# A change to a kernel

A Trainium2 kernel in raw Bass. Each change is traced through the code before it is run; then its result is given, and at the end why.

## The inputs

From the reference program:

~~~python
kernel_name = 'mk_cond_seq_d2_seqx_r4_5a461b'
~~~

The reference program's inputs, by name, type and shape:

~~~text
x: float32 [2, 1024, 256]
itok_B_0_7: int32 [2]
condB_safetyscore: float32 [2]
L0_cond_Wi: float32 [8, 256, 1024]
L0_cond_bi: float32 [8, 1024]
L0_cond_Wo: float32 [8, 1024, 256]
L0_cond_bo: float32 [8, 256]
L0_cond_gamma: float32 [8, 256]
L0_cond_beta: float32 [8, 256]
L1_cond_U: float32 [256, 32]
L1_cond_V: float32 [256, 32]
L1_cond_safety_bias: float32 [256]
L1_cond_gate_w1: float32 [64, 256]
L1_cond_gate_b1: float32 [64]
L1_cond_gate_w2: float32 [1, 64]
L1_cond_gate_b2: float32 [1]
L1_cond_resp_w: float32 [256, 32]
L1_cond_resp_b: float32 [256]
~~~

## The kernel

This version passes the check below. Parts that the changes do not touch are left out, as marked.

~~~python
from contextlib import ExitStack
import concourse.bass as bass
from concourse import mybir
P = 128
F32 = mybir.dt.float32
F32R = mybir.dt.float32r
I32 = mybir.dt.int32
ALU = mybir.AluOpType
ACT = mybir.ActivationFunctionType
AX_X = mybir.AxisListType.X
B, S, H = 2, 1024, 256
E, F = 8, 1024
R = 32
GH = 64
BT = 512
NB = B * S // BT
BPS = NB // B
TB = BT // P
TPS = S // P
NT = B * TPS
KH = H // P
NI = F // P
WC = 4
UPB = 3
GROUPS = tuple((b * TB, TB) for b in range(NB - 1)) + ((NT - 4, 2), (NT - 2, 2))
PROJ_ORDER = (0, 1, 3, 2, 4)
RESP_ORDER = (0, 2, 4, 6, NT - 4, NT - 8, NT - 6, NT - 2)
LN_EPS = 1e-12
GS_EPS = 1e-8
def cond_seq_kernel(nc, x, itok, score, Wi, bi, Wo, bo, gamma, beta, U, V, safety_bias,
                    gate_w1, gate_b1, gate_w2, gate_b2, resp_w, resp_b, out):
    x_v = x.rearrange("b (n p) h -> p (b n) h", p=P)
# ... lines 33 to 36 left out
    with ExitStack() as ctx:
        def sb(name, shape, dt=F32):
            return ctx.enter_context(nc.sbuf_tensor(name, shape, dt))
        def bank(name):
            return ctx.enter_context(nc.psum_tensor(name, [P, 512], F32))
        def sem(name):
            return ctx.enter_context(nc.semaphore(name))
        xr = sb("xr", [P, NT, H])
        xT_hi = sb("xT_hi", [P, 2, KH, BT], F32R)
        xT_lo = sb("xT_lo", [P, 2, KH, BT], F32R)
        wi_raw = sb("wi_raw", [P, KH, F])
        wo_raw = sb("wo_raw", [P, NI, H])
        wi_hi = sb("wi_hi", [P, B, KH, F], F32R)
        wi_lo = sb("wi_lo", [P, B, KH, F], F32R)
        wo_hi = sb("wo_hi", [P, B, NI, H], F32R)
# ... lines 52 to 62 left out
        bi_sb = sb("bi_sb", [B * NI, P])
# ... lines 64 to 73 left out
        ident = sb("ident", [P, P])
# ... lines 75 to 78 left out
        UV = sb("UV", [P, 2, KH, R])
        rw = sb("rw", [P, KH, R])
        UT = sb("UT", [R, H])
        rwT = sb("rwT", [R, H])
        mask = sb("mask", [2 * R, R])
        eye2 = sb("eye2", [2 * R, R])
        gram = sb("gram", [2 * R, R])
        gs = sb("gs", [2 * R, 2 * R])
        gs_row = sb("gs_row", [2 * R, 2, 2 * R])
        gs_n = sb("gs_n", [2 * R, R])
        gs_ne = sb("gs_ne", [2 * R, R])
# ... lines 90 to 93 left out
        gs_d = sb("gs_d", [2 * R, R])
        gs_dn = sb("gs_dn", [2 * R, 1])
        gs_rn = sb("gs_rn", [2 * R, 1])
        Ln = sb("Ln", [2 * R, R])
        LnT = sb("LnT", [2 * R, R])
# ... lines 99 to 125 left out
        dn = [bank(f"dn{i}") for i in range(2)]
        tp = [bank(f"tp{i}") for i in range(2)]
        misc = bank("misc")
        unit_bank = [up[0], up[1], up[2], tp[0], tp[1], misc, up[0], up[1]]
        idx_in = sem("idx_in")
        x_in = [sem(f"x_in{i}") for i in range(NB)]
        wi_in = [sem(f"wi_in{i}") for i in range(WC + 1)]
        wo_in = [sem(f"wo_in{i}") for i in range(B)]
        bi_in = sem("bi_in")
        bo_in = sem("bo_in")
        rows_in = [sem(f"rows_in{i}") for i in range(B)]
        uv_in = sem("uv_in")
# ... lines 138 to 142 left out
        gram_pe = sem("gram_pe")
        setup_pe = sem("setup_pe")
# ... lines 145 to 150 left out
        tx_hi = sem("tx_hi")
        tx_lo = sem("tx_lo")
        th_done = sem("th_done")
        th_out = sem("th_out")
        wi0_hi = sem("wi0_hi")
        wi0_lo = sem("wi0_lo")
        wo0_hi = sem("wo0_hi")
        wo0_lo = sem("wo0_lo")
        w1_hi = sem("w1_hi")
        wi1_lo = sem("wi1_lo")
        wo1_lo = sem("wo1_lo")
        up_done = sem("up_done")
        gelu_done = sem("gelu_done")
# ... lines 164 to 180 left out
        norms_in = sem("norms_in")
        norm_done = sem("norm_done")
        alg_pe = sem("alg_pe")
        alg_dve = sem("alg_dve")
# ... lines 185 to 199 left out
        block = ctx.enter_context(nc.Block())
        WCUT = F // WC
        KCUT = NI // WC
        resp_banks = [up[2], misc, up[2], misc, up[2], dn[0], dn[1], tp[1]]
        POOL_PAIR = len(RESP_ORDER) - 2
        sum_banks = [tp[1], dn[1]]
        WARM = 9
        ACT_STATS = (NB - 1) * TB
        GS_UNITS = ((0, 2, 4, 7), (1, 3, 5, 7), (1, 3, 5, 7), (0, 2, 4, 6))
        gs_places = [(0, "start", 0)]
        for blk in range(NB):
            gs_places += [(blk, "up", it) for it in GS_UNITS[blk]]
            gs_places += [(blk, "turn", 0)] + [(blk, "down", t) for t in range(TB)]
        gs_at = {place: i for i, place in enumerate(gs_places) if i < R}
        def wi_cut(t, b, c):
            return t[:, b, :, c * WCUT:(c + 1) * WCUT]
        def wo_cut(t, b, c):
            return t[:, b, c * KCUT:(c + 1) * KCUT, :]
        @block.sync
        def _(sp):
            sp.dma_start(idx[:], itok.rearrange("(a n) -> a n", a=1)).then_inc(idx_in, 16)
            sp.dma_start(xr[:, 0:TB, :], x_v[:, 0:TB, :]).then_inc(x_in[0], 16)
            sp.dma_start(UV[:, 0, :, :], U.rearrange("(k p) r -> p k r", p=P)).then_inc(uv_in, 16)
            sp.wait_ge(idx_in, 16)
            e = [sp.value_load(idx[0:1, 0:1], min_val=0, max_val=E - 1)]
            def wi_of(b):
                return Wi_rows[bass.ds(e[b] * H, H), :].rearrange("(k p) i -> p k i", p=P)
            def wo_of(b):
                return Wo_rows[bass.ds(e[b] * F, F), :].rearrange("(k p) h -> p k h", p=P)
            def rows_of(b):
                for j, src in enumerate((gamma, beta)):
                    sp.dma_start(gb[:, b, j, :],
                                 src[bass.ds(e[b], 1), :].to_broadcast([P, H])).then_inc(rows_in[b], 16)
            for c in range(WC):
                cut = slice(c * WCUT, (c + 1) * WCUT)
                sp.dma_start(wi_raw[:, :, cut], wi_of(0)[:, :, cut]).then_inc(wi_in[c], 16)
                if c == 0:
                    e += [sp.value_load(idx[0:1, b:b + 1], min_val=0, max_val=E - 1) for b in range(1, B)]
                    for b in range(B):
                        sp.dma_start(bi_sb[b * NI:(b + 1) * NI, :],
                                     bi_rows[bass.ds(e[b] * NI, NI), :]).then_inc(bi_in, 16)
            sp.dma_start(wo_raw[:], wo_of(0)).then_inc(wo_in[0], 16)
            for b in range(B):
                sp.dma_start(bo2[:, b, :], bo[bass.ds(e[b], 1), :].to_broadcast([2, H])).then_inc(bo_in, 16)
            rows_of(0)
            sp.dma_start(xr[:, TB:2 * TB, :], x_v[:, TB:2 * TB, :]).then_inc(x_in[1], 16)
            sp.dma_start(w1_sb[:], gate_w1).then_inc(gate_in, 16)
            sp.dma_start(b1c[:], gate_b1.rearrange("(n a) -> n a", a=1)).then_inc(gate_in, 16)
            sp.dma_start(w2c[:], gate_w2.rearrange("a n -> n a")).then_inc(gate_in, 16)
            sp.dma_start(b2c[:], gate_b2.rearrange("(a n) -> a n", a=1).to_broadcast([P, 1])).then_inc(gate_in, 16)
            sp.dma_start(sc_sb[:], score.rearrange("(a n) -> a n", a=1).to_broadcast([P, B])).then_inc(gate_in, 16)
            sp.dma_start(rw[:], resp_w.rearrange("(k p) r -> p k r", p=P)).then_inc(rw_in, 16)
            rows_of(1)
            sp.wait_ge(consts, 3)
            for j, src in enumerate((resp_b, safety_bias, resp_b, safety_bias)):
                sp.dma_start(bias_raw[96 + j:97 + j, :],
                             src.rearrange("(a n) -> a n", a=1)).then_inc(bias_in, 16)
            sp.wait_ge(wi0_hi, WC)
            sp.wait_ge(wi0_lo, WC)
            sp.dma_start(wi_raw[:], wi_of(1)).then_inc(wi_in[WC], 16)
            for i in range(2, NB):
                sp.dma_start(xr[:, i * TB:(i + 1) * TB, :],
                             x_v[:, i * TB:(i + 1) * TB, :]).then_inc(x_in[i], 16)
            sp.wait_ge(wo0_hi, WC)
            sp.wait_ge(wo0_lo, WC)
            sp.dma_start(wo_raw[:], wo_of(1)).then_inc(wo_in[1], 16)
            for j, d in enumerate(RESP_ORDER):
                if j == POOL_PAIR:
                    sp.wait_ge(fin_pool, 1)
                else:
                    sp.wait_ge(fin_dve, j + 1 - (j > POOL_PAIR))
                sp.dma_start(out_v[:, d:d + 2, :], xr[:, d:d + 2, :]).then_inc(out_done, 16)
            n = 16 * len(RESP_ORDER)
            sp.wait_ge(out_done, n)
        @block.gpsimd
        def _(pool):
            g = nc.gpsimd
            count = {}
            def finish(ins, done=pool_seq):
                count[done.name] = count.get(done.name, 0) + 1
                ins.then_inc(done, 1)
                pool.wait_ge(done, count[done.name])
            finish(g.memset(ident[:], 0.0))
            finish(g.affine_select(out=ident[:], in_=ident[:], compare_op=ALU.not_equal, fill=1.0, base=0,
                                   pattern=[[-1, P]], channel_multiplier=1), consts)
            finish(g.memset(below[:], 1.0))
            finish(g.affine_select(out=below[:], in_=below[:], compare_op=ALU.is_gt, fill=0.0, base=0,
                                   pattern=[[-1, P]], channel_multiplier=1), consts)
            finish(g.memset(half_pos[:], 0.5))
            finish(g.memset(ones[:], 1.0))
            finish(g.memset(half_neg[:], -0.5))
            finish(g.memset(neg_two[:], -2.0))
            finish(g.memset(bias_raw[:], 0.0), consts)
            finish(g.memset(bo_mov[:].bitcast(F32), 0.0))
            finish(g.memset(bo_sta[:].bitcast(F32), 0.0), consts)
            def gs_factor(i):
                pool.wait_ge(row_done, i + 1)
                d = gs_row[:, i % 2, i:i + 1]
                last = i == R - 1
                finish(g.tensor_tensor(gs_n[:, i:i + 1], d, half_pos[0:2 * R, :], ALU.pow))
                finish(g.tensor_scalar(gs_ne[:, i:i + 1], gs_n[:, i:i + 1], GS_EPS, None, ALU.add),
                       norms_in if last else pool_seq)
                if not last:
                    finish(g.tensor_tensor(gs_f[:, i:i + 1], gs_ne[:, i:i + 1], neg_two[0:2 * R, :],
                                           ALU.pow), f_done)
            def inv_std(d):
                pool.wait_ge(stat_done, d + 1)
                finish(g.tensor_tensor(rstd[:, d:d + 1], ve[:, d:d + 1], half_neg[:], ALU.pow), rstd_done)
            def gs_next(blk, phase, n):
                i = gs_at.get((blk, phase, n), R)
                if i + 1 < R:
                    gs_factor(i + 1)
            gs_factor(0)
            gs_next(0, "start", 0)
            for blk in range(NB):
                for it in range(NI):
                    gs_next(blk, "up", it)
                    if blk >= 1 and it == 0:
                        inv_std(blk * TB - 1)
                gs_next(blk, "turn", 0)
                for t in range(TB):
                    gs_next(blk, "down", t)
                    if t < TB - 1 or blk == NB - 1:
                        inv_std(blk * TB + t)
            d = RESP_ORDER[POOL_PAIR]
            pool.wait_ge(fin_act, 1)
            finish(g.tensor_tensor(xr[:, d:d + 2, :], scaled[:], xr[:, d:d + 2, :], ALU.add), fin_pool)
        @block.scalar
        def _(act):
            act.wait_ge(consts, 1)
            nc.scalar.activation(act_t[:, 0:1], ident[:, 0:1], ACT.Gelu)
            act.dma_start(UV[:, 1, :, :], V.rearrange("(k p) r -> p k r", p=P)).then_inc(uv_in, 16)
            def tx_evac(blk, k):
                act.wait_ge(tx_done, KH * blk + k + 1)
                nc.scalar.activation(xT_hi[:, blk % 2, k, :], tp[k][:], ACT.Copy).then_inc(tx_hi, 1)
            def th_evac(g):
                d, n = GROUPS[g]
                blk, t = divmod(d, TB)
                o = hsT[:, blk, :, t * P:(t + n) * P]
                if g == len(GROUPS) - 1:
                    act.wait_ge(th_done, KH * g + 1)
                    nc.scalar.activation(o, tp[0][:, 0:KH * n * P].rearrange("p (k t) -> p k t", k=KH),
                                         ACT.Copy).then_inc(th_out, 1)
                    return
                for k in range(KH):
                    act.wait_ge(th_done, KH * g + k + 1)
                    nc.scalar.activation(o[:, k, :], tp[k][:, 0:n * P], ACT.Copy,
                                         accum_out=hs_sum[:, g, k:k + 1]).then_inc(th_out, 1)
            def gelu(u):
                blk, it = divmod(u, NI)
                b = blk // BPS
                act.wait_ge(up_done, u + 1)
                bias = biT[:, b * NI + it:b * NI + it + 1]
                nc.scalar.activation(h_hi[:, it, :], unit_bank[it][:], ACT.Gelu, bias=bias)\
                  .then_inc(gelu_done, 1)
                nc.scalar.activation(unit_bank[it][:], unit_bank[it][:], ACT.Gelu, bias=bias)\
                  .then_inc(hf_done, 1)
            def w1_part(n):
                m, c = divmod(n, WC)
                if m == 0:
                    act.wait_ge(wi_in[WC], 16)
                    o, raw = wi_cut(wi_hi, 1, c), wi_raw[:, :, c * WCUT:(c + 1) * WCUT]
                else:
                    act.wait_ge(wo_in[1], 16)
                    o, raw = wo_cut(wo_hi, 1, c), wo_raw[:, c * KCUT:(c + 1) * KCUT, :]
                nc.scalar.activation(o, raw, ACT.Copy).then_inc(w1_hi, 1)
            def proj_hi(j):
                d, n = GROUPS[PROJ_ORDER[j]]
                act.wait_ge(pj_done, j + 1)
                nc.scalar.activation(proj[0:96, d * P:(d + n) * P], up[j % 2][0:96, 0:n * P],
                                     ACT.Copy).then_inc(pj_hi, 1)
            def gate_relu(b):
                act.wait_ge(z_done, 2 * b + 1)
                nc.scalar.activation(h1[:, b:b + 1], misc[0:GH, 4:5], ACT.Relu, bias=b1c[:],
                                     scale=1.0 / S).then_inc(g_act, 1)
            def gate_tanh(b):
                act.wait_ge(z_done, 2 * b + 2)
                nc.scalar.activation(act_t[:, b:b + 1], misc[:, 8:9], ACT.Tanh, bias=b2h[:],
                                     scale=0.5).then_inc(g_act, 1)
            def w0_part(c):
                act.wait_ge(wi_in[c], 16)
                nc.scalar.activation(wi_cut(wi_hi, 0, c), wi_raw[:, :, c * WCUT:(c + 1) * WCUT],
                                     ACT.Copy).then_inc(wi0_hi, 1)
            def squares(d):
                act.wait_ge(r_done, d + 1)
                nc.scalar.activation(neg_mu[:, d:d + 1], r_sum[:, d:d + 1], ACT.Copy,
                                     scale=-1.0 / H).then_inc(mu_done, 1)
                act.wait_ge(mu_done, d + 1)
                nc.scalar.activation(sq[:], xr[:, d, :], ACT.Square, bias=neg_mu[:, d:d + 1],
                                     accum_out=sq_sum[:, d:d + 1]).then_inc(sq_done, 1)
            tx_evac(0, 0)
            w0_part(0)
            tx_evac(0, 1)
            w0_part(1)
            act.wait_ge(setup_pe, 1)
            nc.scalar.activation(biT[:], misc[:, 0:B * NI], ACT.Copy).then_inc(setup_act, 1)
            w0_part(2)
            act.wait_ge(setup_act, 1)
            for blk in range(NB):
                if blk >= 1:
                    squares(blk * TB - 1)
                for it in range(NI):
                    gelu(blk * NI + it)
# ... lines 403 to 410 left out
                if blk == 0:
                    act.wait_ge(gate_in, 80)
                    nc.scalar.activation(mod_t[:], sc_sb[:], ACT.Tanh, scale=0.5).then_inc(gate_act, 1)
                    act.wait_ge(setup_pe, 2)
                    nc.scalar.activation(w1T[:].rearrange("p k n -> p (k n)"), misc[:, 0:KH * GH],
                                         ACT.Copy).then_inc(setup_act, 1)
                    squares(0)
                    act.wait_ge(setup_pe, 3)
                    nc.scalar.activation(UT[:], misc[0:R, 0:H], ACT.Copy)
                    nc.scalar.activation(rwT[:], misc[0:R, H:2 * H], ACT.Copy).then_inc(setup_act, 1)
# ... lines 421 to 456 left out
        def _(dve):
            v = nc.vector
            seq = [0]
            def link(ins):
                seq[0] += 1
                ins.then_inc(dve_seq, 1)
                dve.wait_ge(dve_seq, seq[0])
            def tx_rest(blk, k):
                dve.wait_ge(tx_hi, KH * blk + k + 1)
                v.tensor_tensor(xT_lo[:, blk % 2, k, :], tp[k][:],
                                xT_hi[:, blk % 2, k, :].bitcast(F32), ALU.subtract).then_inc(tx_lo, 1)
            def wi_rest(b, c, done):
                v.tensor_tensor(wi_cut(wi_lo, b, c), wi_raw[:, :, c * WCUT:(c + 1) * WCUT],
                                wi_cut(wi_hi, b, c).bitcast(F32), ALU.subtract).then_inc(done, 1)
            def wo_rest(b, c, done):
                v.tensor_tensor(wo_cut(wo_lo, b, c), wo_raw[:, c * KCUT:(c + 1) * KCUT, :],
                                wo_cut(wo_hi, b, c).bitcast(F32), ALU.subtract).then_inc(done, 1)
            def w1_rest(n):
                m, c = divmod(n, WC)
                dve.wait_ge(w1_hi, n + 1)
                (wi_rest, wo_rest)[m](1, c, (wi1_lo, wo1_lo)[m])
            def gs_spread(i):
                if i < R:
                    if i > 0:
                        dve.wait_ge(gsu_done, i)
                    v.stream_shuffle(gs_row[:, i % 2, i:], gs[:, i:], [i] * R).then_inc(row_done, 1)
            def gs_outer(i):
                if i + 1 < R:
                    dve.wait_ge(row_done, i + 1)
                    v.tensor_scalar(gs_t[:], gs_row[:, i % 2, i + 1:R + i + 1], gs[:, i:i + 1],
                                    mask[:, i:i + 1], ALU.mult, ALU.mult).then_inc(key_done, 1)
            def gs_eliminate(i):
                if i + 1 < R:
                    cols = slice(i + 1, R + i + 1)
                    dve.wait_ge(f_done, i + 1)
                    dve.wait_ge(key_done, i + 1)
                    v.scalar_tensor_tensor(out=gs[:, cols], in0=gs_t[:],
                                           scalar=gs_f[:, i:i + 1], in1=gs[:, cols],
                                           op0=ALU.mult, op1=ALU.subtract, reverse1=True)\
                     .then_inc(gsu_done, 1)
            def gs_step(i):
                gs_eliminate(i)
                gs_spread(i + 1)
                gs_outer(i + 1)
            def bo_split():
                dve.wait_ge(bo_in, 16 * B)
                dve.wait_ge(consts, 4)
                v.tensor_copy(bo_sta[0:2, :], bo_sgn[:].to_broadcast([2, P]))
                link(v.tensor_copy(bo_hi2[:], bo2[:]))
                v.scalar_tensor_tensor(out=bo_mov[0:2, :, :], in0=bo2[:], scalar=ident[0:2, 1:2],
                                       in1=bo_hi2[:].bitcast(F32), op0=ALU.mult, op1=ALU.subtract,
                                       reverse1=True).then_inc(bo_done, 1)
            def h_low(u):
                dve.wait_ge(hf_done, u + 1)
                v.tensor_tensor(h_lo[:, u % NI, :], unit_bank[u % NI][:],
                                h_hi[:, u % NI, :].bitcast(F32), ALU.subtract).then_inc(hlo_done, 1)
            def ln_sum(d):
                dve.wait_ge(down_done, d + 1)
                if d < ACT_STATS:
                    v.scalar_tensor_tensor(out=xr[:, d, :], in0=dn[d % 2][:, 0:H], scalar=ones[:],
                                           in1=xr[:, d, :], op0=ALU.mult, op1=ALU.add,
                                           accum_out=r_sum[:, d:d + 1]).then_inc(r_done, 1)
                else:
                    v.tensor_tensor(xr[:, d, :], dn[d % 2][:, 0:H], xr[:, d, :], ALU.add).then_inc(r_done, 1)
            def ln_partial(d):
                dve.wait_ge(r_done, d + 1)
                v.bn_stats(bn6[:, d, :], xr[:, d, :]).then_inc(bn_done, 1)
            def ln_moments(d):
                dve.wait_ge(bn_done, d - ACT_STATS + 1)
                v.bn_aggr(mv[:, d, :], bn6[:, d, :]).then_inc(mv_done, 1)
            def ln_guard(d):
                if d < ACT_STATS:
                    dve.wait_ge(sq_done, d + 1)
                    v.tensor_scalar(ve[:, d:d + 1], sq_sum[:, d:d + 1], 1.0 / H, LN_EPS,
                                    ALU.mult, ALU.add).then_inc(stat_done, 1)
                else:
                    dve.wait_ge(mv_done, d - ACT_STATS + 1)
                    v.tensor_scalar(ve[:, d:d + 1], mv[:, d, 1:2], LN_EPS, None, ALU.add)\
                     .then_inc(stat_done, 1)
            def ln_gamma(d):
                if d % TPS == 0:
                    dve.wait_ge(rows_in[d // TPS], 32)
                if d < ACT_STATS:
                    dve.wait_ge(sq_done, d + 1)
                    mu, center = neg_mu[:, d:d + 1], ALU.add
                else:
                    dve.wait_ge(mv_done, d - ACT_STATS + 1)
                    mu, center = mv[:, d, 0:1], ALU.subtract
                v.scalar_tensor_tensor(out=xr[:, d, :], in0=xr[:, d, :], scalar=mu,
                                       in1=gb[:, d // TPS, 0, :], op0=center, op1=ALU.mult)\
                 .then_inc(y_done, 1)
            def ln_beta(d):
                dve.wait_ge(y_done, d + 1)
                dve.wait_ge(rstd_done, d + 1)
                v.scalar_tensor_tensor(out=xr[:, d, :], in0=xr[:, d, :], scalar=rstd[:, d:d + 1],
                                       in1=gb[:, d // TPS, 1, :], op0=ALU.mult, op1=ALU.add)\
                 .then_inc(hs_done, 1)
            def proj_rest(j):
                d, n = GROUPS[PROJ_ORDER[j]]
                o = proj[64:96, d * P:(d + n) * P]
                dve.wait_ge(pj_hi, j + 1)
                v.tensor_tensor(o, up[j % 2][64:96, 0:n * P], o.bitcast(F32), ALU.subtract)\
                 .then_inc(pj_lo, 1)
            def gate_strength(b):
                dve.wait_ge(g_act, 2 * b + 2)
                link(v.tensor_scalar(act_s[:, b:b + 1], act_t[:, b:b + 1], 0.5, 0.5, ALU.mult, ALU.add))
                v.tensor_tensor(strength[:, b:b + 1], act_s[:, b:b + 1], mod_s[:, b:b + 1], ALU.mult)\
                 .then_inc(str_done, 1)
                dve.wait_ge(str_done, b + 1)
            def final(j):
                d = RESP_ORDER[j]
                dve.wait_ge(fin_pe, j + 1)
                tiles = xr[:, d:d + 2, :].rearrange("p t h -> p (t h)")
                v.scalar_tensor_tensor(out=tiles, in0=resp_banks[j][:],
                                       scalar=strength[:, d // TPS:d // TPS + 1], in1=tiles,
                                       op0=ALU.mult, op1=ALU.add).then_inc(fin_dve, 1)
            dve.wait_ge(consts, 2)
            for q in range(2):
# ... lines 575 to 577 left out
                v.tensor_copy(gs[rows, R:2 * R], ident[rows, rows])
            link(v.tensor_tensor(row_t[96:P, 0:1], ident[96:P, 96:97], ident[96:P, 97:98], ALU.add))
            link(v.tensor_tensor(row_m[96:P, :], ident[96:P, 98:99], ident[96:P, 99:100], ALU.add))
            v.tensor_tensor(row_w[96:P, :], row_t[96:P, 0:1], row_m[96:P, :], ALU.subtract)\
             .then_inc(weights_done, 1)
            v.tensor_scalar(bo_sgn[:], ident[0:2, 1:2], -2.0, 1.0, ALU.mult, ALU.add)
            dve.wait_ge(gram_pe, 1)
            v.tensor_copy(gram[:], dn[0][0:2 * R, 0:R])
            link(v.tensor_copy(gs[:, 0:R], dn[0][0:2 * R, 0:R]))
            gs_spread(0)
            gs_outer(0)
            tx_rest(0, 0)
            dve.wait_ge(wi0_hi, 1)
            wi_rest(0, 0, wi0_lo)
            tx_rest(0, 1)
            gs_step(0)
            for c in (1, 2):
                dve.wait_ge(wi0_hi, c + 1)
                wi_rest(0, c, wi0_lo)
            for blk in range(NB):
                for it in range(NI):
                    u = blk * NI + it
                    if blk == 0 and 2 <= it < 2 + WC:
                        if it == 2:
                            dve.wait_ge(wo_in[0], 16)
                        c = it - 2
                        v.tensor_copy(wo_cut(wo_hi, 0, c), wo_raw[:, c * KCUT:(c + 1) * KCUT, :])\
                         .then_inc(wo0_hi, 1)
                    h_low(u)
                    if blk == 0 and it == 1:
                        bo_split()
                    if blk == 0 and it + 3 < WC:
                        dve.wait_ge(wi0_hi, it + 4)
                        wi_rest(0, it + 3, wi0_lo)
                    if blk == 0 and it >= NI - 2:
                        for c in (2 * (it - NI + 2), 2 * (it - NI + 2) + 1):
                            dve.wait_ge(wo0_hi, c + 1)
                            wo_rest(0, c, wo0_lo)
                    if (blk, "up", it) in gs_at:
                        gs_step(gs_at[blk, "up", it])
                    if blk >= 1 and it == 0:
                        ln_guard(blk * TB - 1)
                        ln_gamma(blk * TB - 1)
                    if blk >= 1 and it == 1:
                        ln_beta(blk * TB - 1)
                    if 1 <= blk <= BPS and it == 2:
                        w1_rest(blk * WC - 1)
                    if blk == NB - 1 and it == NI - 2:
                        dve.wait_ge(norms_in, 1)
                        v.tensor_tensor(gs_d[:], gs_ne[:], eye2[:], ALU.mult).then_inc(norm_done, 1)
                    if blk == NB - 1 and it == NI - 1:
                        dve.wait_ge(norm_done, 1)
                        v.reduce_sum(gs_dn[:], gs_d[:], axis=AX_X).then_inc(norm_done, 1)
                        dve.wait_ge(norm_done, 2)
                        v.reciprocal(gs_rn[:], gs_dn[:]).then_inc(norm_done, 1)
                        dve.wait_ge(norm_done, 3)
                        v.tensor_scalar(Ln[:], gs[:, R:2 * R], gs_rn[:], None, ALU.mult)\
                         .then_inc(norm_done, 1)
                        dve.wait_ge(norm_done, 4)
                        v.transpose(LnT[:], Ln[:]).then_inc(alg_dve, 1)
                if blk + 1 < NB:
                    for k in range(KH):
                        tx_rest(blk + 1, k)
                if (blk, "turn", 0) in gs_at:
                    gs_step(gs_at[blk, "turn", 0])
                for t in range(TB):
                    d = blk * TB + t
                    step = gs_at.get((blk, "down", t), R)
                    if blk == 3 and t == 0:
                        dve.wait_ge(alg_pe, 1)
                        v.tensor_copy(gw_sb[R:2 * R, :], up[2][R:2 * R, 0:R])
                        v.tensor_copy(uo_top[:], misc[0:R, 0:R]).then_inc(alg_dve, 1)
                        uo = misc[:, 0:KH * R].rearrange("p (k r) -> p k r", k=KH)
                        for k in range(KH):
                            last = v.tensor_copy(urep[:, k, :, :],
                                                 uo[:, k, :].unsqueeze(1).to_broadcast([P, 3, R]))
                        last.then_inc(alg_dve, 1)
                    if blk == 3 and t == 1:
                        dve.wait_ge(alg_pe, 2)
                        v.tensor_copy(vtv[:], up[2][0:R, 0:R].unsqueeze(1).to_broadcast([R, 3, R]))
                        v.tensor_copy(ur[:], misc[0:R, 0:H]).then_inc(alg_dve, 1)
                        dve.wait_ge(alg_pe, 3)
                        link(v.tensor_copy(g_hi[0:96, :], misc[0:96, 0:H]))
# ... lines 661 to 693 left out
                if blk == 0:
                    dve.wait_ge(gate_act, 1)
                    v.tensor_scalar(b2h[:], b2c[:], 0.5, None, ALU.mult)
                    v.tensor_copy(w2rep[:], w2c[:].to_broadcast([GH, P]))
                    v.tensor_scalar(mod_s[:], mod_t[:], 0.5, 0.5, ALU.mult, ALU.add).then_inc(gate_dve, 1)
                if blk == 2:
                    gate_strength(0)
            dve.wait_ge(sum_pe, 1)
            for k in range(KH):
                v.tensor_copy(hs_sum[:, len(GROUPS) - 1, k:k + 1], sum_banks[k][:, 0:1]).then_inc(sum_dve, 1)
            proj_rest(3)
            gate_strength(1)
# ... lines 706 to 709 left out
        @block.tensor
        def _(pe):
            def keep_warm(n):
                for _ in range(n):
                    nc.tensor.matmul(up[0][:, 0:P], ident[:], ident[:], start=True, stop=True)
            def x_transposes(blk, k):
                pe.wait_ge(x_in[blk], 16)
                if blk >= 1:
                    pe.wait_ge(hlo_done, (blk - 1) * NI + 4 + k)
                for t in range(TB):
                    last = nc.tensor.transpose(tp[k][:, t * P:(t + 1) * P],
                                               xr[:, blk * TB + t, k * P:(k + 1) * P], ident[:])
                last.then_inc(tx_done, 1)
            def hs_transposes(g):
                d, n = GROUPS[g]
                pe.wait_ge(hs_done, d + n)
                for k in range(KH):
                    if g + 2 < NB:
                        pe.wait_ge(tx_lo, KH * (g + 2) + k + 1)
                    else:
                        pe.wait_ge(th_out, KH * (g - 1) + k + 1)
                    for t in range(n):
                        last = nc.tensor.transpose(tp[k][:, t * P:(t + 1) * P],
                                                   xr[:, d + t, k * P:(k + 1) * P], ident[:])
                    last.then_inc(th_done, 1)
            def last_transposes(t):
                d, n = GROUPS[-1]
                pe.wait_ge(hs_done, d + t + 1)
                pe.wait_ge(th_out, KH * (len(GROUPS) - 1))
                for k in range(KH):
                    last = nc.tensor.transpose(tp[0][:, (k * n + t) * P:(k * n + t + 1) * P],
                                               xr[:, d + t, k * P:(k + 1) * P], ident[:])
                if t == n - 1:
                    last.then_inc(th_done, 1)
            def up_unit(u):
                blk, it = divmod(u, NI)
                b, s = blk // BPS, blk % 2
                if it >= NI - 2:
                    pe.wait_ge(hlo_done, u - 5)
                if it == 3 and blk >= 2:
                    pe.wait_ge(th_out, KH * (blk - 1))
                if it == 5 and blk == 0:
                    pe.wait_ge(setup_act, 1)
                if it == 5 and blk == 1:
                    pe.wait_ge(setup_act, 3)
                if it == 5 and blk == 3:
                    pe.wait_ge(g_act, 2)
                cut = slice(it * P, (it + 1) * P)
                hh, hl, lh = (wi_hi, xT_hi), (wi_hi, xT_lo), (wi_lo, xT_hi)
                order = [(0, hh), (0, hl), (1, hh), (0, lh), (1, lh), (1, hl)]
                for n, (k, (w, xs)) in enumerate(order):
                    if it == 0:
                        pe.wait_ge(tx_lo if xs is xT_lo else tx_hi, KH * blk + k + 1)
                    if blk == 0 and k == 0 and xs is xT_hi:
                        pe.wait_ge(wi0_lo if w is wi_lo else wi0_hi, it * WC // NI + 1)
                    if blk == BPS and it == 0 and n == 0:
                        pe.wait_ge(wi1_lo, WC - 1)
                    if blk == BPS and it == NI - NI // WC and n == 0:
                        pe.wait_ge(wi1_lo, WC)
                    last = nc.tensor.matmul(unit_bank[it][:], w[:, b, k, cut], xs[:, s, k, :],
                                            start=(n == 0), stop=(n == len(order) - 1))
                last.then_inc(up_done, 1)
            def down_tile(d):
                blk, t = divmod(d, TB)
                b = blk // BPS
                if d >= 2:
                    pe.wait_ge(r_done, d - 1)
                cut = slice(t * P, (t + 1) * P)
                new_wo = t == 0 and blk in (0, BPS)
                parts = [(h_hi, wo_hi), (h_lo, wo_hi), (h_hi, wo_lo)] if t == 0 and blk == 0 else \
                        [(h_hi, wo_hi), (h_hi, wo_lo), (h_lo, wo_hi)]
                if t == 0:
                    order = [(k, part) for part in parts[:2] for k in range(NI - 1)] \
                        + [(NI - 1, part) for part in parts[:2]] + [(k, parts[2]) for k in range(NI)]
                else:
                    order = [(k, part) for k in range(NI) for part in parts]
                if d == 0:
                    pe.wait_ge(bo_done, 1)
                nc.tensor.matmul(dn[d % 2][:, 0:H], bo_sta[:], bo_mov[:, b, :], start=True, stop=False)
                for n, (k, (h, w)) in enumerate(order):
                    if t == 0:
                        pe.wait_ge(hlo_done if h is h_lo else gelu_done, blk * NI + k + 1)
                    if new_wo:
                        c = k // KCUT
                        if w is wo_hi and blk == 0:
                            pe.wait_ge(wo0_hi, c + 1)
                        elif w is wo_hi:
                            pe.wait_ge(w1_hi, WC + c + 1)
                        elif w is wo_lo and blk == BPS:
                            pe.wait_ge(wo1_lo, c + 1)
                        elif w is wo_lo:
                            pe.wait_ge(wo0_lo, c + 1)
                    last = nc.tensor.matmul(dn[d % 2][:, 0:H], h[:, k, cut], w[:, b, k, :],
                                            start=False, stop=(n == len(order) - 1))
                    if blk + 1 < NB and (t, n) == (0, NI - 2 if blk == 0 else 2 * NI - 3):
                        for k in range(KH):
                            x_transposes(blk + 1, k)
                    if blk >= 1 and (t, n) == (1, 12):
                        hs_transposes(blk - 1)
                    if blk == 3:
                        beside(t, n)
                last.then_inc(down_done, 1)
# ... lines 812 to 861 left out
            def last_sums(t):
                d, n = GROUPS[-1]
                pe.wait_ge(hs_done, d + t + 1)
                if t == 0:
                    pe.wait_ge(th_out, KH * (len(GROUPS) - 1))
                    pe.wait_ge(r_done, NT)
                for k in range(KH):
                    last = nc.tensor.matmul(sum_banks[k][:, 0:1], xr[:, d + t, k * P:(k + 1) * P],
                                            ones[:], start=(t == 0), stop=(t == n - 1))
                if t == n - 1:
                    last.then_inc(sum_pe, 1)
# ... lines 873 to 888 left out
            def gate_out(b):
                pe.wait_ge(g_act, 2 * b + 1)
                nc.tensor.matmul(misc[:, 8:9], w2rep[:], h1[:, b:b + 1], start=True, stop=True)\
                  .then_inc(z_done, 1)
# ... lines 893 to 907 left out
                                            proj[:, (d + t) * P:(d + t + 1) * P],
                                            resp_rhs[:], start=True, stop=True)
                last.then_inc(fin_pe, 1)
            pe.wait_ge(consts, 1)
            keep_warm(WARM)
            x_transposes(0, 0)
            pe.wait_ge(uv_in, 32)
            for m in range(2):
                for k in range(KH):
                    last = nc.tensor.matmul(dn[0][m * R:(m + 1) * R, 0:R], UV[:, m, k, :], UV[:, m, k, :],
                                            start=(k == 0), stop=(k == KH - 1))
            last.then_inc(gram_pe, 1)
            x_transposes(0, 1)
            pe.wait_ge(bi_in, 32)
            nc.tensor.transpose(misc[:, 0:B * NI], bi_sb[:], ident[0:B * NI, 0:B * NI])\
              .then_inc(setup_pe, 1)
            for blk in range(NB):
                for it in range(NI):
                    up_unit(blk * NI + it)
                for t in range(TB):
                    if blk == 0 and t == 1:
                        pe.wait_ge(gate_in, 80)
                        pe.wait_ge(setup_act, 1)
                        for k in range(KH):
                            last = nc.tensor.transpose(misc[:, k * GH:(k + 1) * GH],
                                                       w1_sb[:, k * P:(k + 1) * P], ident[0:GH, 0:GH])
                        last.then_inc(setup_pe, 1)
                    if blk == 0 and t == 2:
                        pe.wait_ge(rw_in, 16)
# ... lines 937 to 939 left out
                        for k in range(KH):
                            last = nc.tensor.transpose(misc[0:R, H + k * P:H + (k + 1) * P],
                                                       rw[:, k, :], ident[:])
                        last.then_inc(setup_pe, 1)
                    if blk == 2 and t == 2:
                        pe.wait_ge(gate_dve, 1)
# ... lines 946 to 965 left out
_INS = ["x", "itok_B_0_7", "condB_safetyscore", "L0_cond_Wi", "L0_cond_bi", "L0_cond_Wo", "L0_cond_bo",
# ... lines 967 to 969 left out
def kernel(**inputs):
# ... lines 971 to 976 left out
    for name in _INS:
        a = _np.ascontiguousarray(inputs[name])
        arrays[f"in_{name}"] = a
        args.append(nc.dram_tensor(f"in_{name}", a.shape, _mybir.dt.from_np(a.dtype), kind="ExternalInput").ap())
    out = nc.dram_tensor("out_0", (B, S, H), _mybir.dt.float32, kind="ExternalOutput").ap()
# ... lines 982 to 985 left out
~~~

## The check

Each version is built for the chip and then run in the instruction-level simulator with its race detector on. The run must end, and the outputs must be finite and agree with the reference within bounds. A version can fail by a data race, a semaphore race, a deadlock, NaN or inf, wrong values, a read of memory that it has not written, or a refusal by the build. The simulator fills memory that was never written with NaN and refuses most reads of bytes that still belong to an earlier tile. The race detector takes semaphore waits and drains, with what follows from them, as order. Queue order serves between TensorE's matmuls and transposes, except in the row-tile case below; on another engine it does not order a compute instruction's write after an earlier compute instruction's read, whatever the distance. It also counts as data races, when nothing orders them, two engines on one PSUM bank and 32-partition quadrant, reads included; two matmuls from different row tiles of one tiling mode into one bank and quadrant; and two Pool instructions in which different Q7 cores both read or both write the same 16 partitions, the cores being counted from each operand's start partition. A wait on an engine's compute instruction covers its earlier compute instructions. Most reads of SBUF or PSUM bytes last written under another tensor's name are refused, padding included.

## Change 1, to the kernel above

~~~diff
--- before.py
+++ after.py
@@ -154,6 +154,8 @@
         th_out = sem("th_out")
         wi0_hi = sem("wi0_hi")
         wi0_lo = sem("wi0_lo")
+        wi00_hi = sem("wi00_hi")
+        x0_in = sem("x0_in")
         wo0_hi = sem("wo0_hi")
         wo0_lo = sem("wo0_lo")
         w1_hi = sem("w1_hi")
@@ -203,10 +205,10 @@
         resp_banks = [up[2], misc, up[2], misc, up[2], dn[0], dn[1], tp[1]]
         POOL_PAIR = len(RESP_ORDER) - 2
         sum_banks = [tp[1], dn[1]]
-        WARM = 9
+        WARM = 7
         ACT_STATS = (NB - 1) * TB
-        GS_UNITS = ((0, 2, 4, 7), (1, 3, 5, 7), (1, 3, 5, 7), (0, 2, 4, 6))
-        gs_places = [(0, "start", 0)]
+        GS_UNITS = ((5,), (0, 2, 3, 5, 7), (0, 2, 3, 5, 7), (0, 2, 4, 6, 7))
+        gs_places = []
         for blk in range(NB):
             gs_places += [(blk, "up", it) for it in GS_UNITS[blk]]
             gs_places += [(blk, "turn", 0)] + [(blk, "down", t) for t in range(TB)]
@@ -218,8 +220,7 @@
         @block.sync
         def _(sp):
             sp.dma_start(idx[:], itok.rearrange("(a n) -> a n", a=1)).then_inc(idx_in, 16)
-            sp.dma_start(xr[:, 0:TB, :], x_v[:, 0:TB, :]).then_inc(x_in[0], 16)
-            sp.dma_start(UV[:, 0, :, :], U.rearrange("(k p) r -> p k r", p=P)).then_inc(uv_in, 16)
+            sp.dma_start(xr[:, 0:TB, 0:P], x_v[:, 0:TB, 0:P]).then_inc(x0_in, 16)
             sp.wait_ge(idx_in, 16)
             e = [sp.value_load(idx[0:1, 0:1], min_val=0, max_val=E - 1)]
             def wi_of(b):
@@ -234,6 +235,7 @@
                 cut = slice(c * WCUT, (c + 1) * WCUT)
                 sp.dma_start(wi_raw[:, :, cut], wi_of(0)[:, :, cut]).then_inc(wi_in[c], 16)
                 if c == 0:
+                    sp.dma_start(xr[:, 0:TB, P:H], x_v[:, 0:TB, P:H]).then_inc(x_in[0], 16)
                     e += [sp.value_load(idx[0:1, b:b + 1], min_val=0, max_val=E - 1) for b in range(1, B)]
                     for b in range(B):
                         sp.dma_start(bi_sb[b * NI:(b + 1) * NI, :],
@@ -254,7 +256,7 @@
             for j, src in enumerate((resp_b, safety_bias, resp_b, safety_bias)):
                 sp.dma_start(bias_raw[96 + j:97 + j, :],
                              src.rearrange("(a n) -> a n", a=1)).then_inc(bias_in, 16)
-            sp.wait_ge(wi0_hi, WC)
+            sp.wait_ge(wi0_hi, WC - 1)
             sp.wait_ge(wi0_lo, WC)
             sp.dma_start(wi_raw[:], wi_of(1)).then_inc(wi_in[WC], 16)
             for i in range(2, NB):
@@ -309,8 +311,10 @@
                 i = gs_at.get((blk, phase, n), R)
                 if i + 1 < R:
                     gs_factor(i + 1)
+            pool.wait_ge(wo_in[0], 16)
+            for c in range(WC):
+                finish(g.tensor_copy(wo_cut(wo_hi, 0, c), wo_raw[:, c * KCUT:(c + 1) * KCUT, :]), wo0_hi)
             gs_factor(0)
-            gs_next(0, "start", 0)
             for blk in range(NB):
                 for it in range(NI):
                     gs_next(blk, "up", it)
@@ -328,6 +332,7 @@
         def _(act):
             act.wait_ge(consts, 1)
             nc.scalar.activation(act_t[:, 0:1], ident[:, 0:1], ACT.Gelu)
+            act.dma_start(UV[:, 0, :, :], U.rearrange("(k p) r -> p k r", p=P)).then_inc(uv_in, 16)
             act.dma_start(UV[:, 1, :, :], V.rearrange("(k p) r -> p k r", p=P)).then_inc(uv_in, 16)
             def tx_evac(blk, k):
                 act.wait_ge(tx_done, KH * blk + k + 1)
@@ -388,11 +393,10 @@
                 nc.scalar.activation(sq[:], xr[:, d, :], ACT.Square, bias=neg_mu[:, d:d + 1],
                                      accum_out=sq_sum[:, d:d + 1]).then_inc(sq_done, 1)
             tx_evac(0, 0)
-            w0_part(0)
             tx_evac(0, 1)
-            w0_part(1)
             act.wait_ge(setup_pe, 1)
             nc.scalar.activation(biT[:], misc[:, 0:B * NI], ACT.Copy).then_inc(setup_act, 1)
+            w0_part(1)
             w0_part(2)
             act.wait_ge(setup_act, 1)
             for blk in range(NB):
@@ -581,33 +585,29 @@
             v.tensor_tensor(row_w[96:P, :], row_t[96:P, 0:1], row_m[96:P, :], ALU.subtract)\
              .then_inc(weights_done, 1)
             v.tensor_scalar(bo_sgn[:], ident[0:2, 1:2], -2.0, 1.0, ALU.mult, ALU.add)
-            dve.wait_ge(gram_pe, 1)
-            v.tensor_copy(gram[:], dn[0][0:2 * R, 0:R])
-            link(v.tensor_copy(gs[:, 0:R], dn[0][0:2 * R, 0:R]))
-            gs_spread(0)
-            gs_outer(0)
+            dve.wait_ge(wi_in[0], 16)
+            v.tensor_copy(wi_cut(wi_hi, 0, 0), wi_raw[:, :, 0:WCUT]).then_inc(wi00_hi, 1)
             tx_rest(0, 0)
-            dve.wait_ge(wi0_hi, 1)
+            dve.wait_ge(wi00_hi, 1)
             wi_rest(0, 0, wi0_lo)
             tx_rest(0, 1)
-            gs_step(0)
             for c in (1, 2):
-                dve.wait_ge(wi0_hi, c + 1)
+                dve.wait_ge(wi0_hi, c)
                 wi_rest(0, c, wi0_lo)
             for blk in range(NB):
                 for it in range(NI):
                     u = blk * NI + it
-                    if blk == 0 and 2 <= it < 2 + WC:
-                        if it == 2:
-                            dve.wait_ge(wo_in[0], 16)
-                        c = it - 2
-                        v.tensor_copy(wo_cut(wo_hi, 0, c), wo_raw[:, c * KCUT:(c + 1) * KCUT, :])\
-                         .then_inc(wo0_hi, 1)
                     h_low(u)
                     if blk == 0 and it == 1:
                         bo_split()
+                    if blk == 0 and it == 3:
+                        dve.wait_ge(gram_pe, 1)
+                        v.tensor_copy(gram[:], dn[1][0:2 * R, 0:R])
+                        link(v.tensor_copy(gs[:, 0:R], dn[1][0:2 * R, 0:R]))
+                        gs_spread(0)
+                        gs_outer(0)
                     if blk == 0 and it + 3 < WC:
-                        dve.wait_ge(wi0_hi, it + 4)
+                        dve.wait_ge(wi0_hi, it + 3)
                         wi_rest(0, it + 3, wi0_lo)
                     if blk == 0 and it >= NI - 2:
                         for c in (2 * (it - NI + 2), 2 * (it - NI + 2) + 1):
@@ -622,19 +622,18 @@
                         ln_beta(blk * TB - 1)
                     if 1 <= blk <= BPS and it == 2:
                         w1_rest(blk * WC - 1)
-                    if blk == NB - 1 and it == NI - 2:
-                        dve.wait_ge(norms_in, 1)
-                        v.tensor_tensor(gs_d[:], gs_ne[:], eye2[:], ALU.mult).then_inc(norm_done, 1)
-                    if blk == NB - 1 and it == NI - 1:
-                        dve.wait_ge(norm_done, 1)
-                        v.reduce_sum(gs_dn[:], gs_d[:], axis=AX_X).then_inc(norm_done, 1)
-                        dve.wait_ge(norm_done, 2)
-                        v.reciprocal(gs_rn[:], gs_dn[:]).then_inc(norm_done, 1)
-                        dve.wait_ge(norm_done, 3)
-                        v.tensor_scalar(Ln[:], gs[:, R:2 * R], gs_rn[:], None, ALU.mult)\
-                         .then_inc(norm_done, 1)
-                        dve.wait_ge(norm_done, 4)
-                        v.transpose(LnT[:], Ln[:]).then_inc(alg_dve, 1)
+                if blk == NB - 1:
+                    dve.wait_ge(norms_in, 1)
+                    v.tensor_tensor(gs_d[:], gs_ne[:], eye2[:], ALU.mult).then_inc(norm_done, 1)
+                    dve.wait_ge(norm_done, 1)
+                    v.reduce_sum(gs_dn[:], gs_d[:], axis=AX_X).then_inc(norm_done, 1)
+                    dve.wait_ge(norm_done, 2)
+                    v.reciprocal(gs_rn[:], gs_dn[:]).then_inc(norm_done, 1)
+                    dve.wait_ge(norm_done, 3)
+                    v.tensor_scalar(Ln[:], gs[:, R:2 * R], gs_rn[:], None, ALU.mult)\
+                     .then_inc(norm_done, 1)
+                    dve.wait_ge(norm_done, 4)
+                    v.transpose(LnT[:], Ln[:]).then_inc(alg_dve, 1)
                 if blk + 1 < NB:
                     for k in range(KH):
                         tx_rest(blk + 1, k)
@@ -713,7 +712,7 @@
                 for _ in range(n):
                     nc.tensor.matmul(up[0][:, 0:P], ident[:], ident[:], start=True, stop=True)
             def x_transposes(blk, k):
-                pe.wait_ge(x_in[blk], 16)
+                pe.wait_ge(x0_in if (blk, k) == (0, 0) else x_in[blk], 16)
                 if blk >= 1:
                     pe.wait_ge(hlo_done, (blk - 1) * NI + 4 + k)
                 for t in range(TB):
@@ -741,9 +740,9 @@
                                                xr[:, d + t, k * P:(k + 1) * P], ident[:])
                 if t == n - 1:
                     last.then_inc(th_done, 1)
+            HH, HL, LH = (wi_hi, xT_hi), (wi_hi, xT_lo), (wi_lo, xT_hi)
             def up_unit(u):
                 blk, it = divmod(u, NI)
-                b, s = blk // BPS, blk % 2
                 if it >= NI - 2:
                     pe.wait_ge(hlo_done, u - 5)
                 if it == 3 and blk >= 2:
@@ -754,21 +753,34 @@
                     pe.wait_ge(setup_act, 3)
                 if it == 5 and blk == 3:
                     pe.wait_ge(g_act, 2)
+                order = [(0, HH), (0, HL), (1, HH), (0, LH), (1, LH), (1, HL)]
+                for n, (k, part) in enumerate(order):
+                    up_product(u, k, part, n == 0, n == len(order) - 1)
+            def up_product(u, k, part, first, final_one):
+                blk, it = divmod(u, NI)
+                b, s = blk // BPS, blk % 2
                 cut = slice(it * P, (it + 1) * P)
-                hh, hl, lh = (wi_hi, xT_hi), (wi_hi, xT_lo), (wi_lo, xT_hi)
-                order = [(0, hh), (0, hl), (1, hh), (0, lh), (1, lh), (1, hl)]
-                for n, (k, (w, xs)) in enumerate(order):
-                    if it == 0:
-                        pe.wait_ge(tx_lo if xs is xT_lo else tx_hi, KH * blk + k + 1)
-                    if blk == 0 and k == 0 and xs is xT_hi:
-                        pe.wait_ge(wi0_lo if w is wi_lo else wi0_hi, it * WC // NI + 1)
-                    if blk == BPS and it == 0 and n == 0:
-                        pe.wait_ge(wi1_lo, WC - 1)
-                    if blk == BPS and it == NI - NI // WC and n == 0:
-                        pe.wait_ge(wi1_lo, WC)
-                    last = nc.tensor.matmul(unit_bank[it][:], w[:, b, k, cut], xs[:, s, k, :],
-                                            start=(n == 0), stop=(n == len(order) - 1))
-                last.then_inc(up_done, 1)
+                w, xs = part
+                if it == 0:
+                    pe.wait_ge(tx_lo if xs is xT_lo else tx_hi, KH * blk + k + 1)
+                if blk == 0 and it * WC < NI:
+                    if w is wi_lo:
+                        pe.wait_ge(wi0_lo, 1)
+                    else:
+                        pe.wait_ge(wi00_hi, 1)
+                elif blk == 0 and k == 0 and xs is xT_hi:
+                    if w is wi_lo:
+                        pe.wait_ge(wi0_lo, it * WC // NI + 1)
+                    else:
+                        pe.wait_ge(wi0_hi, it * WC // NI)
+                if blk == BPS and it == 0 and first:
+                    pe.wait_ge(wi1_lo, WC - 1)
+                if blk == BPS and it == NI - NI // WC and first:
+                    pe.wait_ge(wi1_lo, WC)
+                last = nc.tensor.matmul(unit_bank[it][:], w[:, b, k, cut], xs[:, s, k, :],
+                                        start=first, stop=final_one)
+                if final_one:
+                    last.then_inc(up_done, 1)
             def down_tile(d):
                 blk, t = divmod(d, TB)
                 b = blk // BPS
@@ -911,19 +923,28 @@
             pe.wait_ge(consts, 1)
             keep_warm(WARM)
             x_transposes(0, 0)
-            pe.wait_ge(uv_in, 32)
-            for m in range(2):
-                for k in range(KH):
-                    last = nc.tensor.matmul(dn[0][m * R:(m + 1) * R, 0:R], UV[:, m, k, :], UV[:, m, k, :],
-                                            start=(k == 0), stop=(k == KH - 1))
-            last.then_inc(gram_pe, 1)
+            up_product(0, 0, HH, True, False)
+            up_product(1, 0, HH, True, False)
             x_transposes(0, 1)
             pe.wait_ge(bi_in, 32)
             nc.tensor.transpose(misc[:, 0:B * NI], bi_sb[:], ident[0:B * NI, 0:B * NI])\
               .then_inc(setup_pe, 1)
+            for part in (HL, LH):
+                for u in (0, 1):
+                    up_product(u, 0, part, False, False)
+            pe.wait_ge(uv_in, 32)
+            for m in range(2):
+                for k in range(KH):
+                    last = nc.tensor.matmul(dn[1][m * R:(m + 1) * R, 0:R], UV[:, m, k, :], UV[:, m, k, :],
+                                            start=(k == 0), stop=(k == KH - 1))
+            last.then_inc(gram_pe, 1)
+            for u in (0, 1):
+                for part in (HH, LH, HL):
+                    up_product(u, 1, part, False, part is HL)
             for blk in range(NB):
                 for it in range(NI):
-                    up_unit(blk * NI + it)
+                    if blk > 0 or it > 1:
+                        up_unit(blk * NI + it)
                 for t in range(TB):
                     if blk == 0 and t == 1:
                         pe.wait_ge(gate_in, 80)
~~~

### Trace

1. The diff, hunk by hunk.
   - New semaphores are `wi00_hi` and `x0_in`.
   - `WARM` becomes 7, `GS_UNITS` changes, and the "start" place goes.
   - SP splits the block 0 load of `xr` at column `P` (`x0_in`, `x_in[0]`), loses the U load, and waits `wi0_hi` at `WC - 1`.
   - Pool copies `wo_raw` into `wo_hi` (`wo0_hi`) before `gs_factor(0)`.
   - ACT loads U, drops `w0_part(0)`, and evacuates `biT` before parts 1 and 2.
   - DVE writes `wi_hi` cut 0, takes the gram at it 3 from `dn[1]`, drops the `wo_hi` copies, and moves the norm chain after the block 3 up loop.
   - PE splits `up_unit` into `up_product`, interleaves units 0 and 1, and puts the gram in `dn[1]`.

2. Counts of the elimination places. Block 0 has 1 up + 1 turn + 4 down = 6, so indices 0 to 5. Blocks 1 and 2 have 5 + 5 each, reaching index 25. Block 3 up gives 26 to 30, with `(3, "up", 7)` = 30, and turn is 31. `gs_step(30)` eliminates 30 and spreads 31, so `row_done` reaches 32. Pool at the same place runs `gs_factor(31)`, which raises `norms_in`. `gs_step(31)` issues nothing because every inner test fails. The norm chain now follows the it 7 step, so `dve.wait_ge(norms_in, 1)` can be met and sees the final `gs`. `gs_spread(31)` had waited for `gsu_done` 31, which orders the read of `gs[:, R:2 * R]`.

3. Could Pool and DVE wait on each other? First trip: Pool's `gs_factor(0)` waits for `row_done` 1, raised by DVE at it 3. Before that DVE needs from Pool only `consts` 2 and 4, both already given. At it 5 `gs_step(0)` waits for `f_done` 1, which factor 0 gives. `gs_factor(1)` then waits for `row_done` 2 from that step. Middle trip, block 1 it 0: DVE runs `gs_step(6)`, then `ln_guard(3)`. Pool runs `gs_factor(7)`, then `inv_std(3)`. The orders match, and `ln_beta(3)` comes at it 1. At it 6 DVE needs `wo0_hi`, whose four copies precede `gs_factor(0)`. No cycle appears.

4. Pool copies. `pool.wait_ge(wo_in[0], 16)` precedes the reads; SP issues that DMA before any wait that depends on Pool. Each `finish` counts `wo0_hi` 1 to 4, and Pool is now its only incrementer. DVE `wo_rest` lost its own `wo_in[0]` wait. Is its read of `wo_raw` still ordered? `dve.wait_ge(wo0_hi, c + 1)` follows a Pool copy that followed the DMA, which closes it. The reload waits for `wo0_hi` 4 and `wo0_lo` 4. All operands are in SBUF, so the PSUM ban on GpSimd in the Trainium skill (PSUM page) is not touched. The copy writes F32R from F32. The Trainium skill does not say how GpSimd rounds it; the subtraction takes `wo_hi` as stored, so a small risk remains only there.

5. Renumbered `wi0_hi`. ACT parts 1 and 2 give 1 and 2. Part 3 lies in left-out lines; the old wait for 4, with three parts printed, implies it. The total becomes 3, matching `WC - 1`. DVE waits `c` for cuts 1 and 2, and `it + 3` = 3 for cut 3. PE waits `it * WC // NI`: it 2 and 3 give 1, it 4 and 5 give 2, it 6 and 7 give 3. For it 0 and 1, `it * WC < NI` holds and the waits are `wi00_hi` 1 and `wi0_lo` 1. DVE reads cut 0 of `wi_raw` after `wi_in[0]`; the SP reload waits for `wi0_lo` 4, which covers the earlier DVE copy.

6. Startup order. PE transposes k 0 after `x0_in`, then needs `tx_hi` 1 and `wi00_hi` 1. ACT gives the first at once; DVE gives the second before `tx_rest(0, 0)`. PE then does k 1 (`x_in[0]`), and `setup_pe` follows `bi_in` 32. ACT needs `tx_done` 2, then `setup_pe` 1, both issued without waiting for `wi0_hi`. HL needs `tx_lo` 1; LH needs `wi0_lo` 1. The gram needs `uv_in` 32, the sum of two ACT DMAs issued at the start. The k 1 products need `tx_hi` 2 and `tx_lo` 2. Everything is reachable.

7. Accumulation. Unit 0 opens `up[0]` with start, unit 1 opens `up[1]`. Between them PE writes `tp[1]`, `misc` and `dn[1]`, all other banks, so no `first_mm` clears an open group, the hazard the PSUM page of the Trainium skill describes. Each unit gets six products: HH, HL, LH at k 0 and HH, LH, HL at k 1. `part is HL` closes each, raising `up_done` 1 then 2. The main loop skips `it` 0 and 1 only in block 0. Unit 1 has no tx waits, yet each of its products follows unit 0's waited one on PE.

8. Reuse of `dn[1]`. `down_tile(1)` has no `r_done` wait, so what orders its start after the DVE gram reads at it 3? `down_tile(0)` waits at k 7 for `hlo_done` 8, raised by `h_low(7)`, which DVE issues later. A wait covers DVE's earlier instructions, so both reads of `dn[1]` are done. The `dn[0]` start no longer has a gram reader.

9. Bank reuse. Unit 3 overwrites `tp[0]` after PE has waited for `tx_lo` 1, and unit 4 overwrites `tp[1]` after `tx_lo` 2. Unit 5 takes `misc` after `setup_act` 1, raised by the `biT` evacuation. These are DVE and ACT reads finished before the write.

10. Waits removed with the early gram block. Its `link` used to cover the write of `bo_sgn`, read by `bo_split` at it 1. Now `wi00_hi` is raised by the next DVE instruction, and `dve.wait_ge(wi00_hi, 1)` covers `bo_sgn`. The identity columns of `gs` are covered by the `row_t` link. The new `link` at it 3 covers the gram columns before `gs_spread(0)`, and its count stays in issue order after that of `bo_split`.

11. The two `xr` halves. DVE's `ln_sum(0)` reads and rewrites all 256 columns after `down_done` 1. PE had waited for `x0_in` and `x_in[0]` before that tile, so both DMAs and the transposes are ordered. UV halves are disjoint.

12. Norm chain against `beside`, which is left out: `alg_dve` 1 was already raised after `h_low(31)` and still is. DVE meets `alg_pe` 1 only afterwards, so the printed order is unchanged.

13. Weighing. No fault was found. The riskiest new access is the write of `dn[1]` by `down_tile(1)` after the DVE gram reads, closed by the `hlo_done` wait inside `down_tile(0)`. What remains open is the F32R copy on Pool and the left-out lines. The forecast is a pass.

Verdict before the run: it passes the check (chance of passing: 84 in 100).

### Result

The version passed the check. It also gave the right result on a Trainium2 chip.

## Why change 1 passed

A near version failed with a data race:

~~~text
PsumBankConflict: PSUM bank conflict (core 0): DVE READ(dn0) and the earlier PE WRITE(dn0) both use PSUM bank 3, partitions 0-31, and nothing orders them: the earlier instruction is PE instruction #72 and engine DVE is only synchronized with PE instructions through #44.
Prior Instruction I-1433 :  PE Matmult wait:S[wo0_hi]>=2 out=[dt.float32@dn0_set:[[512, 128], [1, 256]]] in=[dt.float32r@wo_hi_set+512:[[4096, 128], [1, 256]], dt.float32r@h_hi_set+1024:[[4096, 128], [1, 128]]] start_tensor_calc=False stop_tensor_calc=False tile_size=(128, 128) tile_position=(0, 0) 
[cut]
~~~

From that version to this one:

~~~diff
--- before.py
+++ after.py
@@ -603,6 +603,6 @@
                     if blk == 0 and it == 3:
                         dve.wait_ge(gram_pe, 1)
-                        v.tensor_copy(gram[:], dn[0][0:2 * R, 0:R])
-                        link(v.tensor_copy(gs[:, 0:R], dn[0][0:2 * R, 0:R]))
+                        v.tensor_copy(gram[:], dn[1][0:2 * R, 0:R])
+                        link(v.tensor_copy(gs[:, 0:R], dn[1][0:2 * R, 0:R]))
                         gs_spread(0)
                         gs_outer(0)
@@ -936,5 +936,5 @@
             for m in range(2):
                 for k in range(KH):
-                    last = nc.tensor.matmul(dn[0][m * R:(m + 1) * R, 0:R], UV[:, m, k, :], UV[:, m, k, :],
+                    last = nc.tensor.matmul(dn[1][m * R:(m + 1) * R, 0:R], UV[:, m, k, :], UV[:, m, k, :],
                                             start=(k == 0), stop=(k == KH - 1))
             last.then_inc(gram_pe, 1)
~~~

The easiest place to break was the DVE read of the gram result, now at `it == 3` of block 0. `down_tile(0)` opens `dn[0]` after `bo_done` 1, which `bo_split` raises at it 1. Its first products wait only for `gelu_done` and `wo0_hi`, and units 6 and 7 waited for `hlo_done` 1 and 2. None of these covers the later gram copies.

The near version kept the gram in `dn[0]`. Its message names DVE READ(dn0) against PE WRITE(dn0), bank 3, partitions 0-31. The PE instruction waits for `wo0_hi` at 2 and reads `h_hi` at offset 1024, which is the k = 2 product of `down_tile(0)`.

In `dn[1]` the next writer is `down_tile(1)`. PE first passes the `h_lo` products of `down_tile(0)`, where `pe.wait_ge(hlo_done if h is h_lo else gelu_done, blk * NI + k + 1)` asks for `hlo_done` 5 at k = 4, and 8 at k = 7. DVE raises 5 in `h_low(4)`, after the gram copies. That a wait on an engine's compute instruction covers its earlier compute instructions is the check's rule. That two engines must not share a bank and quadrant at once comes from the message, the check and the Trainium skill's PSUM page.

The trace in hindsight. The forecast was right. Step 8 decided it: `down_tile(0)` reaches `hlo_done` 8 before `down_tile(1)` touches `dn[1]`, and "The `dn[0]` start no longer has a gram reader" is exactly what differs from the near version. Recounted: places end at index 31, `gs_step(30)` gives `row_done` 32, and `wi0_hi` totals 3. Step 5 inferred ACT's part 3 from left-out lines, and step 12 set `beside` aside; the pass bears out both. The open doubt in step 4, the F32R copy on Pool, is settled for this kernel by the simulator and by the right result on the chip.

To carry over. When a PSUM read is moved later on its engine, find the next TensorE write into that bank and check that, where no drain of the reading engine stands between, a wait before it names an increment on the moved read itself or on a later compute instruction of that engine, directly or through other waits; waits met by earlier increments of the same engine, such as `bo_done` here, do not cover it.
